# A change to a kernel

A Trainium2 kernel in raw Bass. Each change is traced through the code before it is run; then its result is given, and at the end why.

## The inputs

From the reference program:

~~~python
kernel_name = 'mk_xattn_ffn_d1_seqx_r2_0e7031'
~~~

The reference program's inputs, by name, type and shape:

~~~text
x: float32 [16, 256, 512]
ctx_1024: float32 [16, 256, 512]
L0_xattn_wq: float32 [512, 512]
L0_xattn_wk: float32 [512, 512]
L0_xattn_wv: float32 [512, 512]
L0_xattn_wo_w: float32 [512, 512]
L0_xattn_wo_b: float32 [512]
L0_ffn_W_in: float32 [512, 2048]
L0_ffn_b_in: float32 [2048]
L0_ffn_W_out: float32 [2048, 512]
L0_ffn_b_out: float32 [512]
~~~

## The kernel

This version passes the check below. Parts that the changes do not touch are left out, as marked.

~~~python
from contextlib import ExitStack
import numpy as np
import concourse.bass as bass
from concourse import mybir
ACT = mybir.ActivationFunctionType
ALU = mybir.AluOpType
AX_X = mybir.AxisListType.X
F32 = mybir.dt.float32
F32R = mybir.dt.float32r
BF16 = mybir.dt.bfloat16
F16 = mybir.dt.float16
I32 = mybir.dt.int32
ABSMAX = bass.bass_isa.ReduceOp.absmax
P = 128
NB, S, D = 16, 256, 512
H, DK = 16, 32
FF = 2048
TOK = NB * S
KC = D // P
NC4 = H // KC
WINDOW = 128
# ... lines 22 to 28 stand in the diff
SUB = TT // P
KEPT = 2
SPILT = NT - KEPT
# ... lines 32 to 41 stand in the diff
LN1_STATS = 5
def folded(a, axis):
    return np.concatenate(np.split(a, 2, axis)[:1] + [np.flip(np.split(a, 2, axis)[1], axis)], axis)
def constants():
    half = D // 2
    inv = (1.0 / np.float32(10000.0) ** (np.arange(half, dtype=np.float32) / np.float32(half))).astype(np.float32)
    ang = np.arange(S, dtype=np.float32)[None, :] * inv[:, None]
    cos, sin = folded(np.cos(ang).astype(np.float32), 1), folded(np.sin(ang).astype(np.float32), 1)
# ... lines 50 to 65 stand in the diff
    ctx_cols = ctx_d.rearrange("(c p) t -> p c t", p=P)
    x1_d = nc.dram_tensor("x1_scratch", [TOK, D], F32, kind="Internal").ap()
# ... lines 68 to 74 stand in the diff
    with ExitStack() as ctx:
        def sem(name):
            return ctx.enter_context(nc.semaphore(name))
        def sb(name, shape, dt=F32, where=ctx):
            return where.enter_context(nc.sbuf_tensor(name, shape, dt))
        win_int = sb("win_int", [P, KC, FF], BF16)
        ident = sb("ident", [P, P])
# ... lines 82 to 90 left out
        pa = ExitStack()
        w_hi, w_lo = {}, {}
# ... lines 93 to 95 left out
        rope = sb("rope", [P, 2, 2, S], F32, pa)
        mask = sb("mask", [P, 3 * P], F32, pa)
        sel = sb("sel", [P, H], F32, pa)
        wo_b = sb("wo_b", [P, D], F32, pa)
        q_st = sb("q_st", [P, H, S], F32R, pa)
        k_st = sb("k_st", [P, H, S], F32R, pa)
        part_hi = {n: sb(n + "_hi", [P, KC, S], F32R, pa) for n in ("q", "k")}
        part_lo = {n: sb(n + "_lo", [P, KC, S], F32R, pa) for n in ("q", "k")}
        v_sb = sb("v_sb", [P, 2, 2, H, DK], F32, pa)
        probs = sb("probs", [P, SLOTS, 2, S], F32, pa)
        t_hi = sb("t_hi", [P, KC, S], F32R, pa)
        t_lo = sb("t_lo", [P, KC, S], F32R, pa)
        ctx_raw = sb("ctx_raw", [P, KC, S], F32, pa)
# ... lines 109 to 125 stand in the diff
        rstd = sb("rstd", [P, 2], F32, pa)
        nt_t = sb("nt_t", [P, 2], F32, pa)
        nmr = sb("nmr", [P, 2], F32, pa)
        veps2 = roped[:, 0, 0:2 * NB]
        nt_t2 = roped[:, 1, 0:2 * NB]
        dmax = sb("dmax", [P, 2 * NB], F32, pa)
        w_s = sb("w_s", [P, 4], F32, pa)
# ... lines 133 to 155 left out
        bank = [ctx.enter_context(nc.psum_tensor(f"bank{i}", [P, 512], F32)) for i in range(8)]
        ring = bank[0:2]
        third = [bank[i] for i in (0, 1, 6, 0, 1, 6, 0, 1, 0, 1, 2, 0, 1, 2, 0, 1)]
        before = [max([m for m in range(n) if third[m] is third[n]], default=None) for n in range(H)]
        kv_bank = bank[2:4]
# ... lines 161 to 169 stand in the diff
        ctx_in, xln_in, xres_in, win_in, x1_out = (sem(n) for n in ("ctx_in", "xln_in", "xres_in", "win_in", "x1_out"))
        ln1_chain, ln1_root, ln1_norm = sem("ln1_chain"), sem("ln1_root"), sem("ln1_norm")
        ln2_chain, y2_done, dmax_done = sem("ln2_chain"), sem("y2_done"), sem("dmax_done")
        ln2_first, ln2_end = sem("ln2_first"), sem("ln2_end")
        xt_mm, xt_hi, xt_lo = sem("xt_mm"), sem("xt_hi"), sem("xt_lo")
        ot_hi, ot_lo = sem("ot_hi"), sem("ot_lo")
        c_hi, c_lo = sem("c_hi"), sem("c_lo")
        v_mm, o_mm, v_done = sem("v_mm"), sem("o_mm"), sem("v_done")
        qk_mm = {n: sem(n + "_mm") for n in ("q", "k")}
        rope_step = {n: sem(f"rope_{n}_step") for n in ("q", "k")}
        hi_done = {n: sem(n + "_hi_done") for n in ("q", "k")}
# ... lines 181 to 190 stand in the diff
        passed, idle_done = sem("passed"), sem("idle_done")
        b_in_sem = [sem(f"xq_in{i}") for i in range(2)]
        wo_raw_in = [sem(f"wo_raw_in{i}") for i in range(2)]
        bset, bset_pool = sem("bset"), sem("bset_pool")
        z_done, z_round, z_magic, z_magic_act, qt_mm, qt_hi, qt_lo = (
            sem(n) for n in ("z_done", "z_round", "z_magic", "z_magic_act", "qt_mm", "qt_hi", "qt_lo"))
        h_mm, gelu_done, hmax_done = sem("h_mm"), sem("gelu_done"), sem("hmax_done")
        h_out = [sem(f"h_out{i}") for i in range(4)]
        wo_chain, man_done = sem("wo_chain"), sem("man_done")
        cset, cset_pool = sem("cset"), sem("cset_pool")
        h_in = [sem(f"h_in{i}") for i in range(LOADS)]
        xc_in = [sem(f"xc_in{i}") for i in range(2)]
        xc_b = sem("xc_b")
        hint_done, g_done, ghi_done, glo_done, y_mm, y_done = (
            sem(n) for n in ("hint_done", "g_done", "ghi_done", "glo_done", "y_mm", "y_done"))
        y_out = [sem(f"y_out{i}") for i in range(2)]
        ROPE_OPS = 6
        WQ_OPS = 7
        WO_OPS = 8
        AHEAD = 2
# ... lines 211 to 216 stand in the diff
            step(0, 0, False, False, True, True)
            step(1, 1, False, True, True, True)
            for b in range(2, NB - 2):
# ... lines 220 to 222 left out
        def wait(e, s, value):
            if isinstance(value, int) and value <= 0:
                return
            e.wait_ge(s, value)
        def chain(e, s, base, separate=False):
            n = [0]
            def link(ins):
                n[0] += 1
                ins.then_inc(s, 1)
                e.wait_ge(s, base + n[0])
                if separate:
                    apart(e)
            link.count = n
            return link
# ... lines 237 to 239 left out
        def rsqrt(dve, link, v, r, tmp, rounds=3):
# ... lines 241 to 248 left out
        weight_stage = {"wk": v_flat.rearrange("p (c e) -> p c e", c=KC),
# ... lines 250 to 254 left out
        def _(sp):
# ... lines 256 to 272 left out
            def stack_group(n, j, i):
                rows = slice(DK * i, DK * (i + 1))
# ... lines 275 to 278 left out
                for r, part in enumerate({"k": (part_hi, part_lo, part_hi), "q": (part_hi, part_hi, part_lo)}[n]):
                    sp.dma_start(STACKS[n][DK * r:DK * (r + 1), KC * i:KC * (i + 1)].bitcast(F32),
                                 part[n][rows].bitcast(F32)).then_inc(stacked[n][i], 16)
            def stack_max(b):
                sp.wait_ge(mT_done, MAX_COPIES * b + 1)
                for i in range(1, NC4):
                    sp.dma_start(q_st[MROW:P, KC * i:KC * (i + 1)].bitcast(F32),
                                 q_st[MROW:P, 0:1].bitcast(F32).to_broadcast([P - MROW, KC, S])).then_inc(max_stacked[i - 1], 16)
            def load_xq(n, par):
                wait(sp, qt_mm, n - 1)
# ... lines 289 to 291 left out
            sp.dma_start(ident[:], t["c_ident"]).then_inc(ident_in, 16)
            sp.dma_start(sel[:], t["c_sel"]).then_inc(ident_in, 16)
            sp.dma_start(weight_stage["wk"][:, :, 0:S], wsrc["wk"][:, :, 0:S]).then_inc(wk_in[0], 16)
            load_ctx(0)
            sp.dma_start(weight_stage["wk"][:, :, S:D], wsrc["wk"][:, :, S:D]).then_inc(wk_in[1], 16)
            sp.dma_start(weight_stage["wq"], wsrc["wq"]).then_inc(w_in["wq"], 16)
# ... lines 298 to 304 stand in the diff
            load_ctx(1)
            load_win(0)
            sp.wait_ge(w_lo_done, 3)
            sp.dma_start(weight_stage["wo"], wsrc["wo"]).then_inc(w_in["wo"], 16)
            def stack_part(n, i, r, part):
                sp.dma_start(STACKS[n][DK * r:DK * (r + 1), KC * i:KC * (i + 1)].bitcast(F32),
                             part[n][DK * i:DK * (i + 1)].bitcast(F32)).then_inc(stacked[n][i], 16)
# ... lines 312 to 324 left out
                stack_part("q", i, 2, part_lo)
            for i in range(2, NC4):
                stack_part("q", i, 0, part_hi)
# ... lines 328 to 334 stand in the diff
                if has_xt:
                    load_xln(b + 2)
                stack_max(b)
                if has_proj:
# ... lines 339 to 421 left out
        def _(pe):
# ... lines 423 to 427 left out
            def x_transposes(j, s):
# ... lines 429 to 436 left out
                for c in range(KC):
                    mm = pe.transpose(x_bank[s][:, c * P:(c + 1) * P], x_ln[:, s, c * P:(c + 1) * P], ident[:])
                mm.then_inc(xt_mm, 1)
            def v_tile(j, s, chunks=range(KC)):
# ... lines 441 to 446 left out
                for c in chunks:
                    tok = slice(s * P, (s + 1) * P)
                    mm = split3(pv_bank[s][:], (cT_hi[:, c, tok], cT_lo[:, c, tok]),
                                (w_hi["wv"][:, c], w_lo["wv"][:, c]), c == 0, c == KC - 1)
                if chunks[-1] == KC - 1:
                    mm.then_inc(v_mm, 1)
            def qk_tile(j, which, half, cols=(0, 1)):
# ... lines 454 to 456 left out
                elif which == "k":
# ... lines 458 to 460 left out
                    wait(pe, res_done, 2 * (j - 2) + half - 1)
                    if half == 0:
                        wait(pe, exp_done, H * (j - 1) - 2)
                    if j == 1:
                        pe.wait_ge(rope_step["k"], ROPE_OPS)
# ... lines 466 to 473 stand in the diff
                    e = slice((2 * half + a) * P, (2 * half + a + 1) * P)
                    for c in range(KC):
                        mm = split3(dst[:, a * S:(a + 1) * S], (w_hi[w][:, c, e], w_lo[w][:, c, e]),
                                    (src[0][:, c], src[1][:, c]), c == 0, c == KC - 1)
                if cols[-1] == 1:
                    mm.then_inc(qk_mm[which], 1)
            def o_products(j, has_proj):
                for s in range(2):
                    tok = slice(s * P, (s + 1) * P)
                    pe.wait_ge(ot_hi, 2 * j + s + 1)
                    if s == 0:
                        pe.wait_ge(w_lo_done, 5)
                    if has_proj:
                        pe.wait_ge(rope_step["k"], ROPE_OPS * (j + 3))
# ... lines 488 to 494 left out
                    for c in range(KC):
                        mm = pe.matmul(kv_bank[s][:], t_lo[:, c, tok], w_hi["wo"][:, c], start=False, stop=c == KC - 1)
                        if c == KC - 1:
                            mm.then_inc(o_mm, 1)
                        yield
            def scores(b, n):
                if n % KC == 0:
                    for name in ("k", "q"):
                        pe.wait_ge(stacked[name][n // KC], STAGED * (b + 1))
# ... lines 504 to 522 stand in the diff
                    pe.wait_ge(mT_done, MAX_COPIES * b + n // 2 + 1)
# ... lines 524 to 575 stand in the diff
                    pe.wait_ge(rope_step["q"], ROPE_OPS * (b + 2))
                else:
                    pe.wait_ge(wt_done, b)
                dst = q_bank[0][:].bitcast(BF16)
                for c in range(KC):
                    mm = pe.transpose(dst[:, c * P:(c + 1) * P], w_q[:, c * P:(c + 1) * P], ident_b[:])
                mm.then_inc(wt_mm, 1)
# ... lines 583 to 588 left out
            pe.wait_ge(ident_in, 32)
            pe.wait_ge(const_done, CONSTS)
            pe.wait_ge(w_lo_done, 1)
# ... lines 592 to 608 left out
            def step(b, par, has_c, has_o, has_proj, has_xt):
                tiles = [[] for _ in range(H)]
                heavy = o_products(b - 1, has_proj) if has_o else iter(())
                def some(count):
                    for _ in range(count):
                        next(heavy, None)
# ... lines 615 to 624 left out
                    tiles[15] += [lambda: v_tile(b + 1, 1, range(3, KC))]
                tiles[14] += [lambda: some(0)]
                for n in range(H):
# ... lines 628 to 637 stand in the diff
                        clump(b, par, n // KC - 1, has_proj)
                assert next(heavy, "none") == "none"
# ... lines 640 to 654 stand in the diff
                pe.wait_ge(res_done, 2 * j)
                for s in range(2):
                    tok = slice(s * P, (s + 1) * P)
                    pe.wait_ge(ot_hi, 2 * j + s + 1)
                    for c in range(KC):
                        for w in (w_hi, w_lo):
                            pe.matmul(kv_bank[s][:], t_hi[:, c, tok], w["wo"][:, c], start=c == 0 and w is w_hi, stop=False)
                    pe.wait_ge(ot_lo, 2 * j + s + 1)
# ... lines 663 to 675 stand in the diff
                mm.then_inc(qt_mm, 1)
            first_tile()
            pe.wait_ge(res_done, 2 * NB)
# ... lines 679 to 681 left out
            def q_transposes(n, par):
                for u in range(SUB):
                    pe.wait_ge(z_round, SUB * n + u + 1 - SUB)
                    if u == 0:
                        wait(pe, qt_lo, KC * n)
                        wait(pe, qt_hi, KC * n)
                    for c in range(KC):
                        mm = pe.transpose(bank[4 + c][:, u * P:(u + 1) * P], xq[:, par, u, c * P:(c + 1) * P], ident[:])
                mm.then_inc(qt_mm, 1)
            def hidden_chunk(n, par, f):
                wait(pe, gelu_done, FC * n + f - 3)
                for c in range(KC):
                    if f == 0:
                        pe.wait_ge(qt_lo, KC * n + c + 1)
                    for part in (qT_hi, qT_lo):
                        mm = pe.matmul(bank[f % 4][:], win_int[:, c, f * P:(f + 1) * P], part[:, par, c],
                                       start=c == 0 and part is qT_hi, stop=c == KC - 1 and part is qT_lo)
                mm.then_inc(h_mm, 1)
            def first_chunks():
# ... lines 701 to 704 left out
                for f in range(4):
                    for c in range(KC):
                        if f == 0:
                            pe.wait_ge(qt_lo, c + 1)
                        mm = pe.matmul(bank[f][:], win_int[:, c, f * P:(f + 1) * P], qT_lo[:, 0, c], start=False, stop=c == KC - 1)
# ... lines 710 to 726 left out
            def tile_c(i, par, opening=False, closing=False):
# ... lines 728 to 734 left out
                for f in range(FC - 4 if closing else FC):
                    if opening and f == 0:
# ... lines 737 to 740 left out
                        for u in range(SUB):
                            mm = product(f, u, g_lo)
                    else:
                        both(f)
                        for u in range(SUB):
                            product(f, u, g_hi)
                            mm = product(f, u, g_lo)
                    mm.then_inc(y_mm, 1)
                if closing:
                    for group, chunks in (((0, 1), range(FC - 4, FC - 1)), ((0, 1), range(FC - 1, FC)), ((2, 3), range(FC - 4, FC))):
                        for u in group:
                            for f in chunks:
# ... lines 753 to 755 left out
                                mm = product(f, u, g_lo)
# ... lines 757 to 766 left out
        def _(act):
            def split_hi(which, j, src=roped):
                act.wait_ge(rope_step[which], ROPE_OPS * (j + 1))
                for i in range(NC4):
                    wait(act, stacked[which][i], STAGED * j)
                act.copy(part_hi[which][:], src[:]).then_inc(hi_done[which], 1)
            def ctx_hi(j):
                act.wait_ge(ctx_in, 16 * (j + 1))
                wait(act, v_mm, 2 * j)
                act.copy(cT_hi[:], ctx_raw[:]).then_inc(c_hi, 1)
            def root1(j):
                act.wait_ge(ln1_chain, LN1_OPS * j + LN1_STATS)
                act.activation(nt_t[:], veps[:], ACT.Ln).then_inc(ln1_root, 1)
                act.wait_ge(ln1_root, 2 * j + 1)
                act.activation(rstd[:], nt_t[:], ACT.Exp, scale=-0.5).then_inc(ln1_root, 1)
            def norm1(j):
                act.wait_ge(ln1_chain, LN1_OPS * (j + 1))
                for s in range(2):
                    act.activation(x_ln[:, s], x_ln[:, s], ACT.Identity, bias=nmr[:, s:s + 1],
                                   scale=rstd[:, s:s + 1]).then_inc(ln1_norm, 1)
            def lead(src, s, done):
                act.copy(t_hi[:, :, s * P:(s + 1) * P], src[s][:].rearrange("p (c t) -> p c t", c=KC)).then_inc(done, 1)
            def xt_lead(j, s):
                act.wait_ge(xt_mm, 2 * j + s + 1)
                lead(x_bank, s, xt_hi)
            def oT_copy(j, half):
                act.wait_ge(pv_mm, NC4 * j + 2 * (half + 1))
                if half == 0:
# ... lines 795 to 801 stand in the diff
                act.copy(t_hi[:, :, tok], oT[:, :, tok]).then_inc(ot_hi, 1)
            def v_copy(j, par, s):
                act.wait_ge(v_mm, 2 * j + s + 1)
                act.copy(v_sb[:, par, s], pv_bank[s][:].rearrange("p (h d) -> p h d", h=H)).then_inc(v_done, 1)
            def centre(j, s):
                act.wait_ge(ln2_chain, LN2_OPS * j + 3 * s + 2)
                if s == 0:
                    wait(act, dmax_done, 2 * j - 1)
                act.activation(rt[:, s].rearrange("p c t -> p (c t)"), x_res[:, s], ACT.Identity, bias=mv[:, 1, s, 0:1], scale=-1.0).then_inc(y2_done, 1)
# ... lines 811 to 835 stand in the diff
            def wk_hi(half):
                act.wait_ge(wk_in[half], 16)
                e = slice(half * S, (half + 1) * S)
                act.copy(w_hi["wk"][:, :, e], weight_stage["wk"][:, :, e]).then_inc(w_hi_done, 1)
            act.preload_act_table_set("natural_log_exp_and_others")
            root1(0)
            wk_hi(0)
# ... lines 843 to 849 stand in the diff
            act.wait_ge(ident_in, 32)
            act.copy(k_st[MROW:P], sel[MROW:P].rearrange("p (h o) -> p h o", o=1).to_broadcast([P - MROW, H, S])).then_inc(sel_done, 1)
            split_hi("k", 0, oT)
            weight_hi("wo")
            split_hi("q", 0)
            v_copy(0, 0, 0)
            v_copy(0, 0, 1)
            ctx_hi(1)
            root1(1)
# ... lines 859 to 884 stand in the diff
                        root1(b + 2)
                    if n in (8, 9, 10, 11) and not has_proj:
                        first_tile(n - 8)
                oT_copy(b, 0)
                if has_o:
# ... lines 890 to 893 left out
                act.copy(win_int[:, :, bass.ds(b * P, P)],
                         q_bank[0][:].bitcast(BF16)[:, 0:D].rearrange("p (c f) -> p c f", c=KC)).then_inc(wt_done, 1)
# ... lines 896 to 904 left out
            def scale_tile(n, par):
                act.wait_ge(b_in_sem[par], 8 * n + (16 if par == 0 else 8))
                for u in range(SUB):
                    col = bass.ds(SUB * n + u, 1)
                    act.activation(xq[:, par, u], xq[:, par, u], ACT.Identity, bias=x_b[:, col],
                                   scale=x_a[:, col]).then_inc(z_done, 1)
# ... lines 911 to 914 left out
            def tile_b(n, par, spilt, more):
                for f in range(FC):
# ... lines 917 to 927 left out
                    act.activation(dst, bank[f % 4][:], ACT.Gelu, bias=b_in[:, f:f + 1],
                                   scale=g_scale[:, f:f + 1]).then_inc(gelu_done, 1)
# ... lines 930 to 981 left out
        def _(dve):
# ... lines 983 to 1018 left out
            def first_tile():
                link = chain(dve, ln2_first, 0)
                for _ in ln2_scales(link, slice(0, SUB)):
                    pass
                assert link.count[0] == FIRST_OPS
            def residual(j, s):
                dve.wait_ge(o_mm, 2 * j + s + 1)
# ... lines 1026 to 1044 stand in the diff
                cos, sin = rope[:, 0], rope[:, 1]
                s = rope_step[which]
                if half == 0:
                    dve.wait_ge(qk_mm[which], 2 * (j + 1))
                    if which == "k":
                        wait(dve, lo_done["q"], KC * j)
                        wait(dve, dmax_done, 2 * (j - 2))
                    elif not first:
                        dve.wait_ge(lo_done["k"], KC * (j + 1))
                dve.tensor_tensor(rt[:, 0], a, (cos, sin)[half], ALU.mult).then_inc(s, 1)
                dve.tensor_tensor(rt[:, 1], b, (sin, cos)[half], ALU.mult).then_inc(s, 1)
                dve.wait_ge(s, base + 2)
                dve.tensor_tensor(dst[:, 2 * half:2 * half + 2], rt[:, 0], rt[:, 1],
                                  (ALU.subtract, ALU.add)[half]).then_inc(s, 1)
                dve.wait_ge(s, base + 3)
            def rest(src, s, lead, count, done):
                dve.wait_ge(lead, count)
                tok = slice(s * P, (s + 1) * P)
                dve.tensor_tensor(t_lo[:, :, tok], src[s][:].rearrange("p (c t) -> p c t", c=KC),
# ... lines 1064 to 1077 stand in the diff
                link(dve.tensor_reduce(w_s[:, 0:1], w_raw[:], AX_X, ALU.max, apply_absolute_value=True))
                link(dve.tensor_scalar(w_s[:, 1:2], w_s[:, 0:1], QMIN, None, ALU.max))
                link(dve.reciprocal(w_s[:, 2:3], w_s[:, 1:2]))
                link(dve.tensor_scalar(w_s[:, 3:4], w_s[:, 2:3], 127.0, None, ALU.mult))
                link(dve.tensor_scalar(w_raw[:], w_raw[:], w_s[:, 3:4], MAGIC, ALU.mult, ALU.add))
                wait(dve, wt_mm, b)
                link(dve.tensor_scalar(w_q[:], w_raw[:], MAGIC, None, ALU.subtract))
                link(dve.tensor_copy(win_amax[:, bass.ds(b, 1)], w_s[:, 1:2]))
                assert link.count[0] == WQ_OPS
# ... lines 1087 to 1097 stand in the diff
            def ctx_rest(c):
                if c == 0:
                    dve.wait_ge(c_hi, 1)
                dve.tensor_tensor(cT_lo[:, c], ctx_raw[:, c], cT_hi[:, c].bitcast(F32), ALU.subtract).then_inc(c_lo, 1)
            def wk_rest(half):
                dve.wait_ge(w_hi_done, half + 1)
                e = slice(half * S, (half + 1) * S)
                dve.tensor_tensor(w_lo["wk"][:, :, e], weight_stage["wk"][:, :, e], w_hi["wk"][:, :, e].bitcast(F32),
                                  ALU.subtract).then_inc(w_lo_done, 1)
            def q_rest(c):
                if c == 0:
                    dve.wait_ge(hi_done["q"], 1)
                dve.tensor_tensor(part_lo["q"][:, c], roped[:, c], part_hi["q"][:, c].bitcast(F32), ALU.subtract).then_inc(lo_done["q"], 1)
            wk_rest(0)
# ... lines 1112 to 1118 stand in the diff
            rotate(0, "k", 0, oT, True)
            rotate(0, "k", 1, oT, True)
            weight_lo(3, "wv")
# ... lines 1122 to 1125 left out
            dve.wait_ge(c_in, 16 * TABLES)
            ln1_stats(1)
            ln1_finish(1)
# ... lines 1129 to 1147 stand in the diff
                    rotate(b + 1, "q", 0)
                    rotate(b + 1, "q", 1)
                if has_o:
                    residual(b - 1, 0)
                    ln2_moments(b - 1, 0)
                if has_xt:
# ... lines 1154 to 1157 left out
                if has_o:
# ... lines 1159 to 1161 left out
                    largest(b - 1, 1)
            steps(dve, step)
            def ot_rest(j, s):
# ... lines 1165 to 1179 stand in the diff
            ln2_moments(NB - 1, 0)
            largest(NB - 1, 0)
            residual(NB - 1, 1)
            ln2_moments(NB - 1, 1)
            link = chain(dve, ln2_end, 0)
            for _ in ln2_scales(link, slice(SUB, 2 * NB)):
# ... lines 1186 to 1217 left out
            def quantise_wout(j, par):
                link = chain(dve, wo_chain, WO_OPS * j)
                col = bass.ds(j, 1)
# ... lines 1221 to 1306 left out
        def _(pool):
# ... lines 1308 to 1312 left out
            def ctx_lo(j, quarter):
                c = quarter
                if quarter == 0:
                    pool.wait_ge(c_hi, j + 1)
                pool.tensor_tensor(cT_lo[:, c], ctx_raw[:, c], cT_hi[:, c].bitcast(F32), ALU.subtract).then_inc(c_lo, 1)
            def ot_rest(j, s):
                pool.wait_ge(ot_hi, 2 * j + s + 1)
                tok = slice(s * P, (s + 1) * P)
                pool.tensor_tensor(t_lo[:, :, tok], oT[:, :, tok], t_hi[:, :, tok].bitcast(F32), ALU.subtract).then_inc(ot_lo, 1)
            def bias_x(j):
                pool.wait_ge(xres_in, 16 * (j + 1))
                for s in range(2):
                    pool.tensor_tensor(x_res[:, s], x_res[:, s], wo_b[:], ALU.add).then_inc(xres_b, 1)
            def band(b, n):
                pool.wait_ge(exp_done, H * b + n + 1)
# ... lines 1328 to 1333 left out
            for c in range(KC):
                ctx_lo(1, c)
            def step(b, par, has_c, has_o, has_proj, has_xt):
                if has_proj:
                    for c in range(KC):
                        split_lo("k", b + 1, c)
                if has_o:
# ... lines 1341 to 1355 stand in the diff
            pool.drain().then_inc(a_done, 1)
            pool.wait_ge(a_done, 4)
            pool.wait_ge(bset, 1)
# ... lines 1359 to 1361 left out
            pool.wait_ge(b_out_in, 16)
            def bias_tile(i, par):
                pool.wait_ge(xc_in[par], 8 * i + (16 if par == 0 else 8))
                for u in range(SUB):
                    pool.wait_ge(hint_done, FC * i + 6 + 2 * u)
                    pool.tensor_tensor(xq[:, par, u], xq[:, par, u], b_out[:], ALU.add).then_inc(xc_b, 1)
# ... lines 1368 to 1394 left out
~~~

## The check

Each version is built for the chip and then run in the instruction-level simulator with its race detector on. The run must end, and the outputs must be finite and agree with the reference within bounds. A version can fail by a data race, a semaphore race, a deadlock, NaN or inf, wrong values, a read of memory that it has not written, or a refusal by the build. The simulator fills memory that was never written with NaN and refuses most reads of bytes that still belong to an earlier tile.

## Change 1, to the kernel above

~~~diff
--- before.py
+++ after.py
@@ -22,7 +22,6 @@
 STACK = P // DK
 MROW = 3 * DK
 SLOTS = 8
-HOT = DK + NC4 - 1
 FC = FF // P
 TT = 512
 NT = TOK // TT
@@ -32,10 +31,10 @@
 EPS = 1e-5
 SCORE_SCALE = float(np.sqrt(DK))
 CONSTS = 3
-TABLES = 4
+TABLES = 3
 QMIN = 1e-8
 MAGIC = 1.5 * 2.0 ** 23
-NEG = float(np.finfo(np.float32).min)
+FAR = float(np.finfo(np.float32).max)
 LOADS = 8
 RSQRT_SEED = float(0x5F3759DF)
 LN1_OPS = 9
@@ -50,16 +49,13 @@
     lay = lambda a: np.ascontiguousarray(a.reshape(2, P, S).transpose(1, 0, 2).reshape(P, 2 * S).astype(np.float32))
     rope = np.stack([lay(cos), lay(sin)], 1)
     q, k = np.arange(S)[:, None], np.arange(S)[None, :]
-    mask = folded(folded(np.where(np.abs(q - k) <= WINDOW, 0.0, NEG).astype(np.float32), 0), 1)
+    mask = folded(folded(np.where(np.abs(q - k) <= WINDOW, 0.0, FAR).astype(np.float32), 0), 1)
     assert not mask[:P, :P].any() and not mask[P:, P:].any()
     mask = np.concatenate([mask[P:], mask[:P, P:]], 1)
-    hot = np.tile((np.arange(HOT) % NC4 == NC4 - 1).astype(np.float32), (P, 1))
-    row, col = np.arange(P)[:, None], np.arange(P)[None, :]
-    pick = np.stack([row == DK * (col // DK) + i for i in range(NC4)], 1).astype(np.float32)
     sel = np.zeros((P, H), np.float32)
     for h in range(H):
         sel[MROW + h, h] = sel[MROW + H + h, h] = 1.0
-    return {"c_rope": rope, "c_mask": mask, "c_sel": sel, "c_hot": hot, "c_pick": pick, "c_ident": np.eye(P, dtype=np.float32)}
+    return {"c_rope": rope, "c_mask": mask, "c_sel": sel, "c_ident": np.eye(P, dtype=np.float32)}
 def build(nc, t):
     x_d, ctx_d, out_d = t["x"], t["ctxT"], t["out"]
     x_rows = x_d.rearrange("(n s p) d -> n p s d", p=P, s=2)
@@ -68,7 +64,6 @@
     x1_rows = x1_d.rearrange("(n s p) d -> n p s d", p=P, s=2)
     x1_tiles = x1_d.rearrange("(n u p) d -> n p u d", p=P, u=SUB)
     out_tiles = out_d.rearrange("(n u p) d -> n p u d", p=P, u=SUB)
-    den_d = nc.dram_tensor("den_scratch", [P // NC4, NC4 * S], F32, kind="Internal").ap()
     hid_d = nc.dram_tensor("hidden_scratch", [SPILT * FC, P, TT], F32, kind="Internal").ap()
     win_rows = t["winT"].rearrange("(j p) d -> j p d", p=P)
     wout_rows = t["wout"].rearrange("(j p) d -> j p d", p=P)
@@ -109,17 +104,19 @@
         cT_hi = sb("cT_hi", [P, KC, S], F32R, pa)
         cT_lo = sb("cT_lo", [P, KC, S], F32R, pa)
         oT = sb("oT", [P, NC4, S], F32, pa)
-        hot = sb("hot", [P, HOT], F32, pa)
-        pick = sb("pick", [P, NC4, P], F32, pa)
         x_ln = sb("x_ln", [P, 2, D], F32, pa)
         x_res = sb("x_res", [P, 2, D], F32, pa)
         rt = sb("rt", [P, 2, 2, S], F32, pa)
         roped = sb("roped", [P, KC, S], F32, pa)
         w_raw = sb("w_raw", [P, D], F32, pa)
         w_q = sb("w_q", [P, D], BF16, pa)
-        row_max = sb("row_max", [P, 2, H], F32, pa)
-        neg_max = sb("neg_max", [P, 2, P], F32, pa)
-        den_r = neg_max[:].rearrange("p a q -> p (a q)")
+        row_min = sb("row_min", [P, 2, H], F32, pa)
+        row_sum = sb("row_sum", [P, 2, H], F32, pa)
+        lse = sb("lse", [P, 2, H], F32, pa)
+        lse_e = sb("lse_e", [P, 2, H], F32, pa)
+        lse_z = sb("lse_z", [P, 2, H], F32, pa)
+        lse_t = sb("lse_t", [P, 2, H], F32, pa)
+        shift = sb("shift", [P, 2, P], F32, pa)
         bn = sb("bn", [P, 2, 2, 6], F32, pa)
         mv = sb("mv", [P, 2, 2, 2], F32, pa)
         veps = sb("veps", [P, 2], F32, pa)
@@ -161,9 +158,7 @@
         q_bank = bank[4:6]
         pv_bank = bank[6:8]
         x_bank = [bank[4], bank[6]]
-        den_bank = q_bank[1]
-        share = probs[:, 0:2].rearrange("p n k q -> p (n k q)")
-        c_in, rope_in, ident_in, pick_in, b_out_in = (sem(n) for n in ("c_in", "rope_in", "ident_in", "pick_in", "b_out_in"))
+        c_in, rope_in, ident_in, b_out_in = (sem(n) for n in ("c_in", "rope_in", "ident_in", "b_out_in"))
         w_in = {n: sem("in_" + n) for n in ("wk", "wq", "wv", "wo")}
         wk_in = [w_in["wk"], sem("in_wk_second")]
         w_hi_done, w_lo_done, const_done, sel_done = sem("w_hi_done"), sem("w_lo_done"), sem("const_done"), sem("sel_done")
@@ -181,10 +176,10 @@
         lo_done = {n: sem(n + "_lo_done") for n in ("q", "k")}
         stacked = {n: [sem(f"{n}_stacked{i}") for i in range(NC4)] for n in ("q", "k")}
         max_stacked = [sem(f"max_stacked{i}") for i in range(1, NC4)]
-        s_mm, max_done, msplit, mT_mm, mT_done = (sem(n) for n in ("s_mm", "max_done", "msplit", "mT_mm", "mT_done"))
+        s_mm, min_done, sum_done, log_done, lse_chain, mT_mm, mT_done = (
+            sem(n) for n in ("s_mm", "min_done", "sum_done", "log_done", "lse_chain", "mT_mm", "mT_done"))
         st_mm, exp_done, p_ready, pv_mm = sem("st_mm"), sem("exp_done"), sem("p_ready"), sem("pv_mm")
-        den_mm, den_done, den_out, share_in, share_mm, oT_out, onorm = (
-            sem(n) for n in ("den_mm", "den_done", "den_out", "share_in", "share_mm", "oT_out", "onorm"))
+        oT_out = sem("oT_out")
         xres_b, res_done = sem("xres_b"), sem("res_done")
         wq_chain, wt_mm, wt_done = sem("wq_chain"), sem("wt_mm"), sem("wt_done")
         a_done = sem("a_done")
@@ -211,6 +206,7 @@
         LN2_OPS = 6
         FIRST_OPS = 13
         MAX_COPIES = 2
+        LSE_OPS = 5
         STAGED = 16 * (STACK - 1)
         STACKS = {"k": k_st, "q": q_st}
         def steps(e, step):
@@ -298,7 +294,6 @@
             sp.dma_start(rope[:].rearrange("p a b s -> p a (b s)"), t["c_rope"]).then_inc(rope_in, 16)
             sp.dma_start(weight_stage["wv"], wsrc["wv"]).then_inc(w_in["wv"], 16)
             sp.dma_start(mask[:], t["c_mask"]).then_inc(c_in, 16)
-            sp.dma_start(hot[:], t["c_hot"]).then_inc(c_in, 16)
             sp.dma_start(wo_b[:], t["wo_b"]).then_inc(c_in, 16)
             sp.dma_start(b_in[:], t["b_in"]).then_inc(c_in, 16)
             load_xln(1)
@@ -328,7 +323,6 @@
                 stack_part("q", i, 1, part_hi)
                 stack_part("q", i, 2, part_lo)
             load_ctx(2)
-            sp.dma_start(pick[:], t["c_pick"]).then_inc(pick_in, 16)
             def step(b, has_o, has_proj, has_xt, has_next):
                 if has_o:
                     load_xres(b - 1)
@@ -466,8 +460,6 @@
                 elif half == 0:
                     pe.wait_ge(xt_hi, 2 * j + 2)
                     pe.wait_ge(xt_lo, 2 * j + 2)
-                else:
-                    wait(pe, den_done, j - 1)
                 dst = (kv_bank if which == "k" else q_bank)[half]
                 w = "w" + which
                 for a in cols:
@@ -504,19 +496,19 @@
                 if n < 2:
                     wait(pe, exp_done, H * b)
                 else:
-                    pe.wait_ge(max_done, 2 * (H * b + n - 1))
+                    pe.wait_ge(sum_done, 2 * (H * b + n - 1))
                 for qb in range(2):
                     mm = pe.matmul(ring[n % 2][:, qb * S:(qb + 1) * S], q_st[0:MROW, n, qb * P:(qb + 1) * P],
                                    k_st[0:MROW, n], start=True, stop=True)
                 mm.then_inc(s_mm, 1)
             def max_transposes(b, has_proj):
-                pe.wait_ge(msplit, 2 * (b + 1))
+                pe.wait_ge(lse_chain, LSE_OPS * (b + 1))
                 if has_proj:
-                    pe.wait_ge(v_done, 2 * (b + 2))
+                    pe.wait_ge(v_done, 2 * (b + 2) - 1)
                 else:
-                    pe.wait_ge(oT_out, 2 * b)
+                    pe.wait_ge(oT_out, 2 * b - 1)
                 for qb in range(2):
-                    mm = pe.transpose(pv_bank[1][:, qb * P:(qb + 1) * P], neg_max[:, qb], ident[:])
+                    mm = pe.transpose(pv_bank[0][:, qb * P:(qb + 1) * P], shift[:, qb], ident[:])
                 mm.then_inc(mT_mm, 1)
             def scores_t(b, n, has_o, has_proj):
                 if n in (0, 2):
@@ -524,52 +516,37 @@
                 elif n % KC == 0:
                     pe.wait_ge(max_stacked[n // KC - 1], 16 * (b + 1))
                 if n < 2:
-                    pe.wait_ge(max_done, 2 * H * (b + 1))
+                    pe.wait_ge(sum_done, 2 * H * (b + 1))
                 elif n == 10 and has_o:
                     pe.wait_ge(res_done, 2 * (b - 1) + 1)
                 elif n == 10:
                     pe.wait_ge(rope_step["k"], ROPE_OPS * (b + 2))
-                elif n == 2 and has_proj:
-                    pe.wait_ge(v_done, 2 * (b + 2) - 1)
-                elif n == 2:
-                    pe.wait_ge(oT_out, 2 * b - 1)
                 if before[n] is not None:
                     pe.wait_ge(exp_done, H * b + before[n] + 1)
                 for kb in range(2):
                     mm = pe.matmul(third[n][:, kb * S:(kb + 1) * S], k_st[:, n, kb * P:(kb + 1) * P],
                                    q_st[:, n], start=True, stop=True)
                 mm.then_inc(st_mm, 1)
-            def weighted(b, par, i, kb):
+            def weighted(b, par, i, kb, has_proj):
                 if kb == 0:
                     pe.wait_ge(p_ready, H * b + KC * (i + 1))
                     if i == 0:
                         pe.wait_ge(v_done, 2 * (b + 1))
                         pe.wait_ge(exp_done, H * b + 6)
                     elif i == 2:
-                        pe.wait_ge(mT_done, MAX_COPIES * (b + 1))
+                        if has_proj:
+                            pe.wait_ge(v_done, 2 * (b + 2))
+                        else:
+                            pe.wait_ge(oT_out, 2 * b)
                 for c in range(KC):
                     n = KC * i + c
                     mm = pe.matmul(pv_bank[i // 2][DK * c:DK * (c + 1), (i % 2) * S:(i % 2 + 1) * S],
                                    v_sb[:, par, kb, n], probs[:, n % SLOTS, kb], start=kb == 0, stop=kb == 1)
                 if kb == 1:
                     mm.then_inc(pv_mm, 1)
-            def denominators(b, i, kb, has_proj):
-                if i == 0 and kb == 0:
-                    wait(pe, den_done, b)
-                    if has_proj:
-                        pe.wait_ge(rope_step["q"], ROPE_OPS * (b + 2))
-                one_hot = hot[:, NC4 - 1 - i:NC4 - 1 - i + DK]
-                for c in range(KC):
-                    n = KC * i + c
-                    mm = pe.matmul(den_bank[DK * c:DK * (c + 1), 0:S], one_hot, probs[:, n % SLOTS, kb],
-                                   start=i == 0 and kb == 0, stop=i == NC4 - 1 and kb == 1)
-                if kb == 1:
-                    mm.then_inc(den_mm, 1)
             def clump(b, par, i, has_proj):
                 for kb in range(2):
-                    weighted(b, par, i, kb)
-                for kb in range(2):
-                    denominators(b, i, kb, has_proj)
+                    weighted(b, par, i, kb, has_proj)
             def w_transposes(b, has_proj):
                 pe.wait_ge(wq_chain, WQ_OPS * (b + 1))
                 if has_proj:
@@ -628,10 +605,10 @@
                     scores(b, n)
                     for tile in tiles[n]:
                         tile()
-                some(7)
+                some(12)
                 max_transposes(b, has_proj)
                 some(4)
-                for n, count in enumerate((1, 2, 2, 2, 1, 1, 1, 0, 1, 1, 0, 0, 1, 0, 0, 0)):
+                for n, count in enumerate((1, 1, 1, 1, 1, 0, 1, 0, 1, 0, 0, 0, 1, 0, 0, 0)):
                     scores_t(b, n, has_o, has_proj)
                     some(count)
                     if n in (7, 11, 15):
@@ -640,15 +617,6 @@
                 w_transposes(b, has_proj)
                 clump(b, par, NC4 - 1, has_proj)
             steps(pe, step)
-            def last_shares():
-                pe.wait_ge(pick_in, 16)
-                pe.wait_ge(exp_done, H * NB)
-                for s in range(2):
-                    pe.wait_ge(den_done, NB + s)
-                    for i in range(NC4):
-                        mm = pe.matmul(ring[s][:, i * P:(i + 1) * P], pick[:, i], den_r[:, s * P:(s + 1) * P],
-                                       start=True, stop=True)
-                    mm.then_inc(share_mm, 1)
             def last_products():
                 j = NB - 1
                 pe.wait_ge(w_lo_done, 5)
@@ -663,13 +631,11 @@
                     for c in range(KC):
                         mm = pe.matmul(kv_bank[s][:], t_lo[:, c, tok], w_hi["wo"][:, c], start=False, stop=c == KC - 1)
                     mm.then_inc(o_mm, 1)
-            last_shares()
             last_products()
             def first_tile():
                 pe.wait_ge(z_done, SUB)
                 pe.wait_ge(wt_done, NB)
                 pe.wait_ge(oT_out, 2 * NB)
-                pe.wait_ge(den_done, NB + 1)
                 for u in range(SUB):
                     for c in range(KC):
                         mm = pe.transpose(bank[4 + c][:, u * P:(u + 1) * P], xq[:, 0, u, c * P:(c + 1) * P], ident[:])
@@ -795,7 +761,9 @@
                     wait(act, ot_lo, 2 * j)
                 act.copy(oT[:, 2 * half:2 * half + 2].rearrange("p i t -> p (i t)"), pv_bank[half][:]).then_inc(oT_out, 1)
             def ot_lead(j, s, has_q):
-                act.wait_ge(onorm, 2 * (j + 1) if j < NB - 1 else 2 * j + s + 1)
+                act.wait_ge(oT_out, 2 * (j + 1))
+                if s == 0:
+                    wait(act, o_mm, 2 * j)
                 if s == 0 and has_q:
                     act.wait_ge(qk_mm["q"], 2 * (j + 3))
                 tok = slice(s * P, (s + 1) * P)
@@ -811,25 +779,34 @@
             def max_copy(b, i, c=slice(0, KC)):
                 act.wait_ge(mT_mm, b + 1)
                 act.copy(q_st[MROW:P, KC * i + c.start:KC * i + c.stop, :],
-                         pv_bank[1][MROW:P, 0:S].rearrange("p (o t) -> p o t", o=1).to_broadcast([P - MROW, c.stop - c.start, S])).then_inc(mT_done, 1)
+                         pv_bank[0][MROW:P, 0:S].rearrange("p (o t) -> p o t", o=1).to_broadcast([P - MROW, c.stop - c.start, S])).then_inc(mT_done, 1)
             def softmax_exp(b, n):
                 act.wait_ge(st_mm, H * b + n + 1)
                 if n % KC == 0:
-                    wait(act, den_mm, NC4 * b + n // KC - 1)
+                    wait(act, pv_mm, NC4 * b + n // KC - 1)
                 act.activation(probs[:, n % SLOTS].rearrange("p k q -> p (k q)"), third[n][:], ACT.Exp,
-                               scale=SCORE_SCALE).then_inc(exp_done, 1)
+                               scale=-1.0).then_inc(exp_done, 1)
             def first_tile(u):
                 act.wait_ge(b_in_sem[0], 16)
                 act.wait_ge(ln2_first, FIRST_OPS)
                 act.activation(xq[:, 0, u], xq[:, 0, u], ACT.Identity, bias=ln2_b[:, u:u + 1],
                                scale=ln2_r[:, u:u + 1]).then_inc(z_done, 1)
-            def store_sums(j):
-                act.wait_ge(den_done, j + 1)
-                act.dma_start(den_d.rearrange("m (i s) -> (m i) s", s=S), den_r).then_inc(den_out, 16)
-            def spread_shares(j):
-                act.wait_ge(den_out, 16 * (j + 1))
-                rows = den_d.rearrange("m (o e) -> m o e", o=1).to_broadcast([P // NC4, NC4, NC4 * S])
-                act.dma_start(share, rows).then_inc(share_in, 16)
+            def row_sums(b, n):
+                if n == 0:
+                    wait(act, lse_chain, LSE_OPS * b)
+                act.wait_ge(min_done, 2 * (H * b + n + 1))
+                for qb in range(2):
+                    sc = ring[n % 2][:, qb * S:(qb + 1) * S]
+                    act.activation(sc, sc, ACT.Exp, scale=-1.0, bias=row_min[:, qb, n:n + 1],
+                                   accum_out=row_sum[:, qb, n:n + 1]).then_inc(sum_done, 1)
+            def logs(b):
+                act.wait_ge(sum_done, 2 * H * (b + 1))
+                act.activation(lse[:], row_sum[:], ACT.Ln).then_inc(log_done, 1)
+                act.wait_ge(log_done, 2 * b + 1)
+                act.activation(lse_e[:], lse[:], ACT.Exp, scale=-1.0).then_inc(log_done, 1)
+            def wq_scaled():
+                act.wait_ge(w_in["wq"], 16)
+                act.activation(w_hi["wq"][:], weight_stage["wq"], ACT.Copy, scale=-SCORE_SCALE).then_inc(w_hi_done, 1)
             def weight_hi(n):
                 act.wait_ge(w_in[n], 16)
                 act.copy(w_hi[n][:], weight_stage[n]).then_inc(w_hi_done, 1)
@@ -843,7 +820,7 @@
             ctx_hi(0)
             norm1(0)
             wk_hi(1)
-            weight_hi("wq")
+            wq_scaled()
             xt_lead(0, 0)
             xt_lead(0, 1)
             weight_hi("wv")
@@ -859,26 +836,27 @@
             def step(b, par, has_c, has_o, has_proj, has_xt):
                 if has_proj:
                     norm1(b + 1)
-                if has_proj:
-                    xt_lead(b + 1, 0)
-                    xt_lead(b + 1, 1)
-                if has_o:
-                    store_sums(b - 1)
-                    spread_shares(b - 1)
-                if has_proj:
-                    v_copy(b + 1, 1 - par, 0)
-                    split_hi("k", b + 1)
-                if has_o:
-                    ot_lead(b - 1, 0, has_proj)
-                    ot_lead(b - 1, 1, has_proj)
+                for n in range(H):
+                    row_sums(b, n)
+                    if n == 3 and has_proj:
+                        xt_lead(b + 1, 0)
+                        xt_lead(b + 1, 1)
+                    if n == 8 and has_proj:
+                        v_copy(b + 1, 1 - par, 0)
+                    if n == 9 and has_proj:
+                        split_hi("k", b + 1)
+                    if n == 12 and has_o:
+                        ot_lead(b - 1, 0, has_proj)
+                        ot_lead(b - 1, 1, has_proj)
+                logs(b)
                 if has_proj:
                     v_copy(b + 1, 1 - par, 1)
-                if has_xt:
-                    ctx_hi(b + 2)
                 max_copy(b, 0, slice(0, 2))
                 max_copy(b, 0, slice(2, KC))
                 for n in range(H):
                     softmax_exp(b, n)
+                    if n == 4 and has_xt:
+                        ctx_hi(b + 2)
                     if n == 6 and has_proj:
                         split_hi("q", b + 1)
                     if n == 10 and has_xt:
@@ -1026,19 +1004,24 @@
                 if s == 0:
                     dve.wait_ge(xres_b, 2 * (j + 1))
                 dve.tensor_tensor(x_res[:, s], kv_bank[s][:], x_res[:, s], ALU.add).then_inc(res_done, 1)
-            def row_maxima(b, n):
+            def row_minima(b, n):
                 dve.wait_ge(s_mm, H * b + n + 1)
                 apart(dve)
                 for qb in range(2):
                     sc = ring[n % 2][:, qb * S:(qb + 1) * S]
-                    dve.tensor_tensor_reduce(sc, sc, mask[:, (1 - qb) * P:(1 - qb) * P + S], 1.0, NEG, ALU.add, ALU.max,
-                                             row_max[:, qb, n:n + 1]).then_inc(max_done, 1)
-            def split_max(b):
-                dve.wait_ge(max_done, 2 * H * (b + 1))
-                dve.tensor_scalar(neg_max[:, :, MROW:MROW + H].bitcast(F32R), row_max[:], -1.0, None, ALU.mult).then_inc(msplit, 1)
-                dve.wait_ge(msplit, 2 * b + 1)
-                dve.scalar_tensor_tensor(out=neg_max[:, :, MROW + H:P].bitcast(F32R), in0=row_max[:], scalar=-1.0,
-                                         in1=neg_max[:, :, MROW:MROW + H], op0=ALU.mult, op1=ALU.subtract).then_inc(msplit, 1)
+                    dve.tensor_tensor_reduce(sc, sc, mask[:, (1 - qb) * P:(1 - qb) * P + S], 1.0, FAR, ALU.add, ALU.min,
+                                             row_min[:, qb, n:n + 1]).then_inc(min_done, 1)
+            def log_sums(b):
+                hi, lo = shift[:, :, MROW:MROW + H], shift[:, :, MROW + H:P]
+                link = chain(dve, lse_chain, LSE_OPS * b)
+                dve.wait_ge(log_done, 2 * b + 1)
+                link(dve.tensor_tensor(lse_z[:], lse[:], row_min[:], ALU.subtract))
+                dve.wait_ge(log_done, 2 * b + 2)
+                link(dve.tensor_tensor(lse_t[:], row_sum[:], lse_e[:], ALU.mult))
+                link(dve.scalar_tensor_tensor(out=lse_z[:], in0=lse_t[:], scalar=-1.0, in1=lse_z[:], op0=ALU.add, op1=ALU.add))
+                link(dve.tensor_copy(hi.bitcast(F32R), lse_z[:]))
+                link(dve.tensor_tensor(lo.bitcast(F32R), lse_z[:], hi, ALU.subtract))
+                assert link.count[0] == LSE_OPS
             def rotate(j, which, half, dst=roped, first=False):
                 base = ROPE_OPS * j + 3 * half
                 a, b = (z[:].rearrange("p (c s) -> p c s", c=2) for z in (q_bank if which == "q" else kv_bank))
@@ -1064,14 +1047,6 @@
                                   t_hi[:, :, tok].bitcast(F32), ALU.subtract).then_inc(done, 1)
             def xt_rest(j, s):
                 rest(x_bank, s, xt_hi, 2 * j + s + 1, xt_lo)
-            def invert(b):
-                dve.wait_ge(den_mm, NC4 * (b + 1))
-                dve.reciprocal(den_r, den_bank[:, 0:S]).then_inc(den_done, 1)
-            def normalise(b, half):
-                dve.wait_ge(oT_out, 2 * b + half + 1)
-                dve.wait_ge(share_in, 16 * (b + 1))
-                part = oT[:, 2 * half:2 * half + 2].rearrange("p i t -> p (i t)")
-                dve.tensor_tensor(part, part, share[:, 2 * half * S:2 * (half + 1) * S], ALU.mult).then_inc(onorm, 1)
             def quantise_win(b):
                 dve.wait_ge(win_in, 16 * (b + 1))
                 link = chain(dve, wq_chain, WQ_OPS * b)
@@ -1087,11 +1062,15 @@
             dve.memset(idle_b, 0.0).then_inc(idle_done, 1)
             ln1_stats(0)
             ln1_finish(0)
-            dve.memset(neg_max[:], 0.0).then_inc(const_done, 1)
+            dve.memset(shift[:], 0.0).then_inc(const_done, 1)
             dve.memset(magic_c[:], MAGIC).then_inc(const_done, 1)
             dve.wait_ge(ident_in, 32)
             dve.tensor_copy(ident_b[:], ident[:]).then_inc(const_done, 1)
             dve.wait_ge(const_done, CONSTS)
+            def wq_rest():
+                dve.wait_ge(w_hi_done, 3)
+                dve.scalar_tensor_tensor(out=w_lo["wq"][:], in0=weight_stage["wq"], scalar=-SCORE_SCALE, in1=w_hi["wq"][:].bitcast(F32),
+                                         op0=ALU.mult, op1=ALU.subtract).then_inc(w_lo_done, 1)
             def weight_lo(i, n):
                 dve.wait_ge(w_hi_done, i + 1)
                 dve.tensor_tensor(w_lo[n][:], weight_stage[n], w_hi[n][:].bitcast(F32), ALU.subtract).then_inc(w_lo_done, 1)
@@ -1112,7 +1091,7 @@
             for c in range(KC):
                 ctx_rest(c)
             wk_rest(1)
-            weight_lo(2, "wq")
+            wq_rest()
             xt_rest(0, 0)
             xt_rest(0, 1)
             dve.wait_ge(rope_in, 16)
@@ -1129,19 +1108,16 @@
             weight_lo(4, "wo")
             def step(b, par, has_c, has_o, has_proj, has_xt):
                 between = {p: [] for p in range(H // 2)}
-                if has_o:
-                    between[0] += [lambda: invert(b - 1)]
-                    between[4] += [lambda: normalise(b - 1, 0), lambda: normalise(b - 1, 1)]
                 if has_proj:
                     between[1] += [lambda: xt_rest(b + 1, 0), lambda: xt_rest(b + 1, 1)]
                     between[2] += [lambda: rotate(b + 1, "k", 0)]
                     between[3] += [lambda: rotate(b + 1, "k", 1)]
                 for n in range(H):
-                    row_maxima(b, n)
+                    row_minima(b, n)
                     if n % 2:
                         for work in between[n // 2]:
                             work()
-                split_max(b)
+                log_sums(b)
                 if not has_proj:
                     first_tile()
                 if has_proj:
@@ -1165,15 +1141,6 @@
                 dve.wait_ge(ot_hi, 2 * j + s + 1)
                 tok = slice(s * P, (s + 1) * P)
                 dve.tensor_tensor(t_lo[:, :, tok], oT[:, :, tok], t_hi[:, :, tok].bitcast(F32), ALU.subtract).then_inc(ot_lo, 1)
-            dve.wait_ge(den_mm, NC4 * NB)
-            for s in range(2):
-                tok = slice(s * P, (s + 1) * P)
-                dve.reciprocal(den_r[:, tok], den_bank[:, tok]).then_inc(den_done, 1)
-            dve.wait_ge(oT_out, 2 * NB)
-            for s in range(2):
-                tok = slice(s * P, (s + 1) * P)
-                dve.wait_ge(share_mm, s + 1)
-                dve.tensor_tensor(oT[:, :, tok], oT[:, :, tok], ring[s][:].rearrange("p (i t) -> p i t", i=NC4), ALU.mult).then_inc(onorm, 1)
             ot_rest(NB - 1, 0)
             ot_rest(NB - 1, 1)
             residual(NB - 1, 0)
@@ -1341,15 +1308,12 @@
                     ot_rest(b - 1, 0)
                     ot_rest(b - 1, 1)
                     bias_x(b - 1)
-                if has_xt:
-                    ctx_lo(b + 2, 0)
-                    ctx_lo(b + 2, 1)
                 for n in range(H):
                     band(b, n)
                     if 6 <= n < 10 and has_proj:
                         split_lo("q", b + 1, n - 6)
-                    if n in (1, 3) and has_xt:
-                        ctx_lo(b + 2, n // 2 + 2)
+                    if 10 <= n < 14 and has_xt:
+                        ctx_lo(b + 2, n - 10)
             steps(pool, step)
             pool.wait_ge(ot_lo, 2 * NB)
             bias_x(NB - 1)
~~~

### Trace

1. Hunks in order.
- Constants: `HOT` goes, `TABLES` 4→3, `NEG` becomes `FAR`.
- Mask uses +FAR; `c_hot`, `c_pick` and `den_d` go.
- SBUF: `hot`, `pick`, `neg_max` go; `row_min`, `row_sum`, `lse`, `lse_e`, `lse_z`, `lse_t`, `shift` come.
- Semaphores: the denominator set goes; `min_done`, `sum_done`, `log_done`, `lse_chain` come, with `LSE_OPS = 5`.
- SP: two loads dropped.
- PE: q half 1 loses its `den_done` wait; `scores` waits on `sum_done`; transposes move to bank 6; `scores_t` n=2 loses a wait; `weighted` i=2 gets new waits; denominators and `last_shares` go; `some` counts change.
- ACT: `ot_lead` waits, `max_copy` source, exp scale, `row_sums`, `logs`, `wq_scaled`, step order.
- DVE: minima, `log_sums`, `wq_rest`; invert and normalise removed.
- Pool: `ctx_lo` at n=10..13.

2. Algebra. `wq_scaled` puts -SCORE_SCALE into wq, so the ring holds -S. DVE adds 0 or FAR and takes the min: `row_min` = -max S. FAR plus a score stays FAR in fp32. ACT computes exp(-x + row_min) = exp(S - max); masked entries give exp(about -3.4e38) = 0, all finite. Each sum is at least about 1, so Ln is safe. `lse_z` = lse + max, corrected by `row_sum*exp(-lse) - 1`, one Newton step with the right sign. `third` then holds -S + lse_z, and `scale=-1.0` yields the normalised probability. The old normalise is no longer needed.

3. The wq low part: stage·(-scale) minus `w_hi`, matching the hi part. Does the count hold? `w_hi_done` is 2 after the wk halves and 3 after wq; `wq_rest` waits for 3, as `weight_lo(2, ...)` did. `w_lo_done` order is kept.

4. Tables: mask, wo_b and b_in give 48 = 16·3. SBUF: 140+2048 bytes go and five 128-byte tiles come, so it shrinks. `shift` is memset in full, 2·128 columns, under the same `const_done` count of 3. Columns 96..111 and 112..127 match `sel` rows MROW+h and MROW+H+h.

5. Ring reuse. PE `scores(b,n)` waits for `sum_done` 2(Hb+n-1). For b=0,n=2 that is 2: both sums of n=0. For n=15 it is 28, n=13 finished. For b=7,n=2 it is 226=2·113, through n=0 of step 7. ACT waits `min_done` 2(Hb+n+1), so both DVE halves have left the bank before ACT enters. At n<2 of `scores_t`, `sum_done` 2H(b+1) clears banks 0 and 1. No two engines share a bank.

6. Statistics reuse. Could `row_sum` be overwritten early? `row_sums(b,0)` waits `lse_chain` 5b, and the same wait covers `lse` and `lse_e`, which ACT rewrites later. `row_min` of b+1 follows `s_mm`, whose matmul follows `exp_done` H(b+1), after ACT's sums. `shift` is rewritten after `s_mm` of b+1, and matmuls start and complete in program order per the Trainium skill's TensorE page, so the transposes have read it. Inside `log_sums`, 5 links match LSE_OPS, and each dependent DVE op has a semaphore wait, as the VectorE page asks for same-engine read-after-write. ACT's `logs` also waits `log_done` 2b+1 between Ln and Exp.

7. Bank 6. The transposes wait `v_done` 2(b+2)-1 = 2b+3, exactly `v_copy(b+1,...,0)`; without projection, `oT_out` 2b-1 is `oT_copy(b-1,0)`. Then `scores_t` n=2 overwrites bank 6: its remaining wait `mT_done` 2b+2 means both `max_copy` reads ended. Clump 0 writes it after `exp_done` Hb+6, past n=2 and n=5. Bank 7 is first written by `weighted` i=2, now behind `v_done` 2(b+2) or `oT_out` 2b. Both are the last readers.

8. Bank 5, with `den_done` removed. q half 1 for b+1 must follow `rotate(b,"q",1)`. `w_transposes` in step b-1 holds PE until `rope_step["q"]` ROPE_OPS·(b+1). For step 0, q half 0 waits `xt_lo` 4, incremented by DVE after `rotate(0,"q",...)`, which waits on its own results. Closed by those waits.

9. Probabilities. `softmax_exp` n=0 waits `pv_mm` 4b-1: i=2 of the previous step, the last user of slots 0..3. n=4 waits 4b (i=3), n=8 waits 4b+1, n=12 waits 4b+2. Clumps 0 and 1 are issued after `scores_t` 7 and 11, so these are reachable.

10. `t_hi`, `t_lo`, `oT`. `ot_lead(j)` waits `oT_out` 2(j+1), `o_mm` 2j and, with q, `qk_mm` 2(j+3)=2(b+2): all earlier readers of `t_hi`. Pool's `ot_rest` waits `ot_hi`, covering `t_lo`. `oT_copy` waits `ot_lo` 2j.

11. Tail. `last_shares` also carried `exp_done` H·NB. Bank 2 was read by exps 10 and 13. `last_products` writes it after `ot_hi`, which follows `oT_out` 32, `pv_mm`, `p_ready` and every `exp_done`. `first_tile` on banks 4..7 keeps `wt_done` NB and `oT_out` 2NB. Nothing is lost with `den_done`.

12. Generator count: old 7+4+13=24; new 12+4+8=24, so the assert stands. At 12 per token block, s=0 is complete before the transposes, and `scores_t` 10 can meet `res_done`.

13. Deadlock. ACT now stops inside the sums. After n=3 it waits `xt_mm`; DVE already needed `xt_hi` after its n=3, so PE's placement limit is unchanged. After n=9 it waits `rope_step["k"]`, produced after DVE n=7. After n=8 it needs `v_tile(b+1,0)` issued before `scores(b,11)`, and after n=12 both q tiles before `scores(b,15)`. The placing lines 615-624 are left out; `tiles[15]` shows only the tail of v tile 1, which `v_copy(...,1)` awaits after `logs`. The PE's `some(12)` needs `ot_lo`: Pool needs `hi_done["k"]` (ACT n=9) and `ot_hi` (n=12), both earlier. No printed cycle.

14. Context path. `ctx_hi(b+2)` at exp n=4 waits `v_mm` 2(b+2), issued already. Pool subtracts at n=10..13 after `c_hi` b+3. SP's `stack_max(b)` precedes any has_proj or next-context work, so a later `load_ctx` wait cannot hold back `max_stacked`.

15. Weighing. The riskiest new access is the shift transpose into bank 6, shared by v tile 0, `scores_t` n=2 and clump 0; `mT_done` 2b+2 and `v_done` 2b+3 close it. The hidden tile placement leaves some deadlock risk. No printed line shows a fault, so the forecast is that it passes.

Verdict before the run: it passes the check (chance of passing: 84 in 100).

### Result

The version passed the check. It also gave the right result on a Trainium2 chip.

## Why change 1 passed

A near version failed with a data race:

~~~text
PsumBankConflict: PSUM bank conflict (core 0): Activation READ(bank0) and the earlier DVE WRITE(bank0) both use PSUM bank 0, partitions 0-31, and nothing orders them: the earlier instruction is DVE instruction #52 and engine Activation is only synchronized with DVE instructions through #51.
[cut]
~~~

From that version to this one:

~~~diff
--- before.py
+++ after.py
@@ -115,4 +115,5 @@
         lse = sb("lse", [P, 2, H], F32, pa)
         lse_e = sb("lse_e", [P, 2, H], F32, pa)
+        lse_z = sb("lse_z", [P, 2, H], F32, pa)
         lse_t = sb("lse_t", [P, 2, H], F32, pa)
         shift = sb("shift", [P, 2, P], F32, pa)
@@ -794,6 +795,6 @@
                 if n == 0:
                     wait(act, lse_chain, LSE_OPS * b)
+                act.wait_ge(min_done, 2 * (H * b + n + 1))
                 for qb in range(2):
-                    act.wait_ge(min_done, 2 * (H * b + n) + qb + 1)
                     sc = ring[n % 2][:, qb * S:(qb + 1) * S]
                     act.activation(sc, sc, ACT.Exp, scale=-1.0, bias=row_min[:, qb, n:n + 1],
@@ -1015,10 +1016,10 @@
                 link = chain(dve, lse_chain, LSE_OPS * b)
                 dve.wait_ge(log_done, 2 * b + 1)
-                link(dve.tensor_tensor(lse[:], lse[:], row_min[:], ALU.subtract))
+                link(dve.tensor_tensor(lse_z[:], lse[:], row_min[:], ALU.subtract))
                 dve.wait_ge(log_done, 2 * b + 2)
                 link(dve.tensor_tensor(lse_t[:], row_sum[:], lse_e[:], ALU.mult))
-                link(dve.scalar_tensor_tensor(out=lse[:], in0=lse_t[:], scalar=-1.0, in1=lse[:], op0=ALU.add, op1=ALU.add))
-                link(dve.tensor_copy(hi.bitcast(F32R), lse[:]))
-                link(dve.tensor_tensor(lo.bitcast(F32R), lse[:], hi, ALU.subtract))
+                link(dve.scalar_tensor_tensor(out=lse_z[:], in0=lse_t[:], scalar=-1.0, in1=lse_z[:], op0=ALU.add, op1=ALU.add))
+                link(dve.tensor_copy(hi.bitcast(F32R), lse_z[:]))
+                link(dve.tensor_tensor(lo.bitcast(F32R), lse_z[:], hi, ALU.subtract))
                 assert link.count[0] == LSE_OPS
             def rotate(j, which, half, dst=roped, first=False):
~~~

The easiest place to break is the score ring. Both query halves of a head lie in one PSUM bank, and ACT now overwrites scores that DVE has just masked in place. `act.wait_ge(min_done, 2 * (H * b + n + 1))` stands before the `qb` loop, so ACT enters only after both DVE writes of that head. PE returns only after both ACT sums, by `sum_done`.

The near version waited inside the loop for `2 * (H * b + n) + qb + 1`. For b=0, n=0 that is 1 at the first half: ACT could read columns 0 to 255 of bank 0 while DVE still wrote columns 256 to 511. The message fits: DVE #52 writes bank 0, and Activation is ordered only through #51. Likely these are halves 1 and 0 of one head, though it prints no source lines.

The deciding rule is the Trainium skill's PSUM page: two engines must be kept apart by bank and 32-partition quadrant, and disjoint columns still collide. The message applies the same rule.

The kernel before the change had no ACT pass over these banks between the DVE maxima and PE's reuse; PE's `max_done` wait guarded that reuse.

The trace in hindsight. Step 5 decided it: "ACT waits `min_done` 2(Hb+n+1), so both DVE halves have left the bank before ACT enters." Its values 28 and 226 = 2·113 recount correctly, as do 24 = 12+4+8 in step 12 and the bank 6 counts in step 7. 

Steps 8, 12, 13 and 14 lean in part on left-out lines: the first q rotation, the yields in `o_products`, the tile placement, and the context loads. The pass settles the stated deadlock doubt and the generator assert for this build. The chip run gave the right result too.

To carry over. When a second engine starts rewriting a PSUM bank in place after another engine that works it in halves, check that its wait covers the last half written in that bank, since disjoint columns do not separate the two engines.
